# A change to a kernel

A Trainium2 kernel in Tile for eight cores. Each change is traced through the code before it is run; then its result is given, and at the end why.

## The inputs

From the reference program:

~~~python
kernel_name = 'mk_prb_d2_jaxref_r4_7aa8d6'
~~~

The reference program's inputs, by name, type and shape, before any split over the cores:

~~~text
L0_attn_x: bfloat16 [2, 2048, 256]
L0_attn_w_qkv: bfloat16 [256, 768]
L0_attn_w_out: bfloat16 [256, 256]
L0_ffn_w1: bfloat16 [1024, 256]
L0_ffn_b1: bfloat16 [1024]
L0_ffn_w2: bfloat16 [256, 1024]
L0_ffn_b2: bfloat16 [256]
L1_attn_time_mix_k: bfloat16 [256]
L1_attn_time_mix_v: bfloat16 [256]
L1_attn_time_mix_r: bfloat16 [256]
L1_attn_W_k: bfloat16 [256, 256]
L1_attn_W_v: bfloat16 [256, 256]
L1_attn_W_r: bfloat16 [256, 256]
L1_attn_W_o: bfloat16 [256, 256]
L1_attn_time_decay: bfloat16 [256]
L1_attn_time_first: bfloat16 [256]
L1_ffn_router: bfloat16 [256, 8]
L1_ffn_experts_gate: bfloat16 [8, 256, 128]
L1_ffn_experts_up: bfloat16 [8, 256, 128]
L1_ffn_experts_down: bfloat16 [8, 128, 256]
L1_ffn_shared_gate: bfloat16 [256, 256]
L1_ffn_shared_up: bfloat16 [256, 256]
L1_ffn_shared_down: bfloat16 [256, 256]
~~~

## The kernel

This version passes the check below.

~~~python
import numpy as np
import ml_dtypes
import concourse.bass as bass
import concourse.tile as tile
from concourse import mybir
F32 = mybir.dt.float32
BF = mybir.dt.bfloat16
I32 = mybir.dt.int32
ALU = mybir.AluOpType
ACTF = mybir.ActivationFunctionType
P = 128
NCH = 4
CH = 512
BLK = 128
HB = BLK + 1
SL = 130
GROUPS = [list(range(8))]
NEG = -1.0e30
ONES = float(np.array([1.0, 1.0], ml_dtypes.bfloat16).view(np.float32)[0])
def input_shard_spec():
    return {"L0_attn_x": ("core_a", None, None)}
def _tables():
    T, D = 2048, 16
    inv = 1.0 / (10000.0 ** (np.arange(0, D, 2, dtype=np.float32) / np.float32(D)))
    fr = np.outer(np.arange(T, dtype=np.float32), inv.astype(np.float32)).astype(np.float32)
    cos, sin = np.cos(fr).T, np.sin(fr).T
    c16 = np.repeat(cos, 2, axis=0)
    s16 = np.repeat(sin, 2, axis=0).copy()
    s16[0::2] *= -1.0
    tq = np.tile(np.concatenate([c16, s16], 0), (4, 1))
    tc_ = np.tile(c16, (8, 1))
    ts_ = np.tile(s16, (8, 1))
    return [np.ascontiguousarray(a).astype(ml_dtypes.bfloat16) for a in (tq, tc_, ts_)]
class CountedPE:
    def __init__(self, eng):
        self.eng, self.cols = eng, 0.0
    def matmul(self, out, lhsT, rhs, **kw):
        part = lhsT.partition_size() / 128.0 if out.partition_size() > 32 else 0.25
        self.cols += part * out.free_size()
        return self.eng.matmul(out, lhsT=lhsT, rhs=rhs, **kw)
    def transpose(self, out, src, ident):
        self.cols += out.free_size()
        return self.eng.transpose(out, src, ident)
def kernel(tc, ins, outs):
    nc = tc.nc
    out = outs[0]
    V, S, G, SY = nc.vector, nc.scalar, nc.gpsimd, nc.sync
    PE = CountedPE(nc.tensor)
    pid = nc.partition_id()
    grp = pid // 4
    j = pid % 4
    tq_d, tc_d, ts_d = [nc.inline_tensor(a, name=n) for a, n in zip(_tables(), ("ropeq", "ropec", "ropes"))]
    ident_np = np.eye(P, dtype=np.float32).astype(ml_dtypes.bfloat16)
    neg_np = np.tril(np.full((P, P), -30000.0, np.float32), -1).astype(ml_dtypes.bfloat16)
    cst_d = nc.inline_tensor(np.concatenate([ident_np, neg_np, np.ones((P, P), ml_dtypes.bfloat16) * ml_dtypes.bfloat16(1.0 / 256)], 1), name="cst")
    hm_np = np.ones((8, P, 4), np.float32)
    hm_np[0, :, 0] = 0.0
    hm_np[4, :, 0] = 0.0
    hm_d = nc.inline_tensor(hm_np, name="hmask")
    x = ins["L0_attn_x"][0]
    from contextlib import ExitStack
    ctx = ExitStack()
    with ctx:
        cp = ctx.enter_context(tc.sbuf_pool(name="const", bufs=1))
        wk = ctx.enter_context(tc.sbuf_pool(name="work", bufs=2))
        pp = ctx.enter_context(tc.sbuf_pool(name="probs", bufs=5))
        ps_s = ctx.enter_context(tc.psum_pool(name="ps_s", bufs=2))
        ps_pv = ctx.enter_context(tc.psum_pool(name="ps_pv", bufs=1))
        ps_mm = ctx.enter_context(tc.psum_pool(name="ps_mm", bufs=3))
        def mm_tile():
            return ps_mm.tile([P, 512], F32, name="mm")
        def tr_tile():
            t = ps_mm.tile([P, 1024], BF, name="trp", tag="mm")
            return t
        ET = mybir.EngineType
        ctx.enter_context(tc.manual_schedule(engines={ET.PE, ET.Activation, ET.DVE, ET.Pool, ET.SP}))
        def after(inst, dep):
            tc.add_manual_dep(inst.ins if hasattr(inst, "ins") else inst, (dep.ins if hasattr(dep, "ins") else dep).name,
                              mybir.DependencyInfo(mybir.DependencyClass.Sync, mybir.DependencyReason.DATA), reason="order")
        xo = cp.tile([P, 4, 256], BF, name="xo")
        for c in range(4):
            (SY if c == 0 else G).dma_start(out=xo[:, c, :], in_=x[bass.ds(j * BLK + CH * c, BLK), :])
        cst = cp.tile([P, 3 * P], BF, name="cst")
        SY.dma_start(out=cst[:], in_=cst_d[:, :])
        ident, causal, onesm = cst[:, 0:P], cst[:, P:2 * P], cst[:, 2 * P:3 * P]
        wqkv = ins["L0_attn_w_qkv"]
        wraw = cp.tile([P, 2, 3, 64], BF, name="wraw")
        for s in range(3):
            S.dma_start(out=wraw[:, :, s, :], in_=wqkv.rearrange("(k p) c -> p k c", p=P)[:, :, bass.ds(j * 64 + 256 * s, 64)])
        tq = cp.tile([P, 2048], BF, name="tq")
        tcos = cp.tile([P, 2048], BF, name="tcos")
        tsin = cp.tile([P, 2048], BF, name="tsin")
        def rope_load(c):
            for d, t in ((tq_d, tq), (tc_d, tcos), (ts_d, tsin)):
                SY.dma_start(out=t[:, CH * c:CH * (c + 1)], in_=d[:, CH * c:CH * (c + 1)])
        rope_load(0)
        w1n = cp.tile([P, 8, 256], BF, name="w1n")
        def mid_loads(dep):
            after(SY.dma_start(out=w1n[:], in_=ins["L0_ffn_w1"].rearrange("(n p) d -> p n d", p=P)), dep)
            rope_load(1)
        w2n = cp.tile([P, 2, 1024], BF, name="w2n")
        xh = cp.tile([4, 256], BF, name="xh")
        hm = cp.tile([P, 4], F32, name="hm")
        vecb = cp.tile([P, 24], BF, name="vecb")
        vec = cp.tile([P, 24], F32, name="vec")
        wn = cp.tile([P, 4, 2, 256], BF, name="wn")
        wout = cp.tile([P, 4, 256], BF, name="wout")
        gate = cp.tile([P, 2, 8, P], BF, name="gate")
        up = cp.tile([P, 2, 8, P], BF, name="up")
        down = cp.tile([P, 8, 256], BF, name="down")
        sgu = cp.tile([P, 2, 2, 256], BF, name="sgu")
        sdown = cp.tile([P, 2, 256], BF, name="sdown")
        rout = cp.tile([P, 2, 8], BF, name="rout")
        rout32 = cp.tile([P, 2, 8], F32, name="rout32")
        b1, b2 = vec[:, 0:8], vec[:, 8:10]
        mixv = [vec[:, 10 + 2 * i:12 + 2 * i] for i in range(3)]
        wdec, ufirst = vec[:, 16:18], vec[:, 18:20]
        def mid2_loads(dep):
            after(SY.dma_start(out=w2n[:], in_=ins["L0_ffn_w2"].rearrange("(n p) d -> p n d", p=P)), dep)
            SY.dma_start(out=vecb[:, 0:8], in_=ins["L0_ffn_b1"].rearrange("(n p) -> p n", p=P))
            for i, n in enumerate(("L0_ffn_b2", "L1_attn_time_mix_k", "L1_attn_time_mix_v", "L1_attn_time_mix_r",
                                   "L1_attn_time_decay", "L1_attn_time_first")):
                SY.dma_start(out=vecb[:, 8 + 2 * i:10 + 2 * i], in_=ins[n].rearrange("(n p) -> p n", p=P))
            for i, n in enumerate(("W_k", "W_v", "W_r", "W_o")):
                SY.dma_start(out=wn[:, i, :, :], in_=ins["L1_attn_" + n].rearrange("(n p) d -> p n d", p=P))
            SY.dma_start(out=xh[0:1, :], in_=x[bass.ds((j * BLK + 2047) % 2048, 1), :])
            for c in range(1, 4):
                SY.dma_start(out=xh[c:c + 1, :], in_=x[bass.ds(j * BLK + (CH * c - 1), 1), :])
            for hh in range(4):
                SY.dma_start(out=wout[32 * hh:32 * hh + 16, :, :],
                             in_=ins["L0_attn_w_out"].rearrange("(g r) c -> r g c", r=64)[16 * hh:16 * hh + 16, :, :])
            rope_load(2)
        def late_loads(dep):
            after(SY.dma_start(out=hm[:], in_=hm_d[bass.ds(pid, 1), :, :].rearrange("a p f -> (a p) f")), dep)
            SY.dma_start(out=rout[:], in_=ins["L1_ffn_router"].rearrange("(k p) e -> p k e", p=P))
            for t, n in ((gate, "experts_gate"), (up, "experts_up")):
                for k in range(2):
                    SY.dma_start(out=t[:, k, :, :], in_=ins["L1_ffn_" + n][:, k * P:(k + 1) * P, :].rearrange("e p d -> p e d"))
            SY.dma_start(out=down[:], in_=ins["L1_ffn_experts_down"].rearrange("e p d -> p e d"))
            for i, n in enumerate(("shared_gate", "shared_up")):
                SY.dma_start(out=sgu[:, i, :, :], in_=ins["L1_ffn_" + n].rearrange("(k p) d -> p k d", p=P))
            SY.dma_start(out=sdown[:], in_=ins["L1_ffn_shared_down"].rearrange("(k p) d -> p k d", p=P))
            rope_load(3)
        def rsqrt(vin, shape, pool, nm):
            y = pool.tile(shape, F32, name=nm + "y")
            V.tensor_scalar(y[:], vin, 1e-5, None, op0=ALU.add)
            G.tensor_tensor(y[:], y[:], neg_half[:], op=ALU.pow)
            return y
        wqk = cp.tile([P, 2, 3, 4, 32], BF, name="wqk")
        def wqk_prep():
            for k in range(2):
                q4 = wraw[:, k, 0, :].rearrange("p (h d) -> p h d", d=16)
                k4 = wraw[:, k, 1, :].rearrange("p (h d) -> p h d", d=16)
                for dst, lo, src, sw in ((0, 0, q4, 0), (0, 16, q4, 1), (1, 0, k4, 0), (1, 16, k4, 0), (2, 0, k4, 1), (2, 16, k4, 1)):
                    o = wqk[:, k, dst, :, lo:lo + 16]
                    if sw:
                        G.tensor_copy(o[:, :, 0:16:2], src[:, :, 1:16:2])
                        V.tensor_copy(o[:, :, 1:16:2], src[:, :, 0:16:2])
                    else:
                        (V if lo == 0 else G).tensor_copy(o, src)
        qT = cp.tile([P, 2048], BF, name="qT")
        kTz = [cp.tile([P, 2048], BF, name=f"kT{i}") for i in range(2)]
        half_mask = cp.tile([P, 2], F32, name="half_mask")
        head_ones = cp.tile([P, 4], BF, name="head_ones")
        nrm = cp.tile([P, 4], F32, name="nrm")
        obuf = cp.tile([P, 4 * CH], BF, name="obuf")
        vv = cp.tile([P, 16, 4, 32], BF, name="vv")
        xs = [cp.tile([P, 2, P], BF, name=f"xs{c}") for c in range(4)]
        xg = [cp.tile([P, 8, 2, P], BF, name=f"xg{c}") for c in range(4)]
        xlast = cp.tile([P, 40, 2], BF, name="xlast")
        eps = cp.tile([P, 1], F32, name="eps")
        V.memset(eps[:], 1e-5)
        neg_half = cp.tile([P, 2], F32, name="neg_half")
        V.memset(neg_half[:], -0.5)
        def ownln(c0, c1, between=None):
            n_ = c1 - c0
            st = wk.tile([P, n_, 6], F32, name=f"st{c0}", bufs=1)
            mv = wk.tile([P, n_, 2], F32, name=f"mv{c0}", bufs=1)
            for n in range(n_):
                V.bn_stats(st[:, n, :], xo[:, c0 + n, :])
            for n in range(n_):
                V.bn_aggr(mv[:, n, :], st[:, n, :])
            rs = wk.tile([P, n_], F32, name=f"rs{c0}", bufs=1)
            S.activation(rs[:], mv[:, :, 1], ACTF.Sqrt, bias=eps[:])
            if between is not None:
                between()
            V.reciprocal(rs[:], rs[:])
            xn = wk.tile([P, n_, 256], BF, name=f"xn{c0}", bufs=1)
            for n in range(n_):
                V.tensor_scalar(xn[:, n, :], xo[:, c0 + n, :], mv[:, n, 0:1], rs[:, n:n + 1], op0=ALU.subtract, op1=ALU.mult)
            for n in range(n_):
                tp = tr_tile()
                for m in range(2):
                    PE.transpose(tp[:, m * P:(m + 1) * P], xn[:, n, m * P:(m + 1) * P], ident)
                last = S.copy(xs[c0 + n][:], tp[:, 0:256].rearrange("p (m t) -> p m t", m=2))
            return last
        def xgather(c):
            with tc.collective(replica_groups=GROUPS, shared_outs=[xg[c][:]], sems=1) as cc:
                (sem,) = cc.sems
                inc = cc.remote_dma_broadcast_einops(xg[c][:], xs[c][:], remote_sem=sem, repeat="R p k t -> S p R k t")
                cc.wait_inc(sem, inc, acquire=[xg[c][:]])
        def xlast_copy(c):
            return G.tensor_copy(xlast[:, 8 + 8 * c:16 + 8 * c, :], xg[c][:, :, :, P - 1])
        def prep(c):
            tcols = slice(CH * c, CH * (c + 1))
            def xr(k):
                return xg[c][:, bass.ds(grp * 4, 4), k, :]
            def proj(w):
                pt = mm_tile()
                for k in range(2):
                    PE.matmul(pt[:], lhsT=wqk[:, k, w, :, :].rearrange("p h d -> p (h d)"), rhs=xr(k), start=(k == 0), stop=(k == 1))
                return pt
            V.tensor_tensor(qT[:, tcols], proj(0)[:], tq[:, tcols], op=ALU.mult)
            sqq = wk.tile([P, 2, CH], BF, name="sqq", bufs=1)
            G.tensor_tensor(sqq[:, 0, :], qT[:, tcols], qT[:, tcols], op=ALU.mult)
            yield 1
            ka = wk.tile([P, CH], BF, name="ka", bufs=1)
            V.tensor_tensor(ka[:], proj(1)[:], tcos[:, tcols], op=ALU.mult)
            yield 1
            kb = wk.tile([P, CH], BF, name="kb", bufs=1)
            V.tensor_tensor(kb[:], proj(2)[:], tsin[:, tcols], op=ALU.mult)
            V.tensor_tensor(ka[:], ka[:], kb[:], op=ALU.add)
            G.tensor_tensor(sqq[:, 1, :], ka[:], ka[:], op=ALU.mult)
            for i in range(2):
                V.tensor_scalar(kTz[i][:, tcols], ka[:], half_mask[:, i:i + 1], None, op0=ALU.mult)
            yield 1
            pv = mm_tile()
            for n in range(4):
                for k in range(2):
                    PE.matmul(pv[:, n * 64:(n + 1) * 64], lhsT=xg[c][:, bass.ds(grp * 4 + n, 1), k, :].rearrange("p a t -> p (a t)"), rhs=wraw[:, k, 2, :],
                              start=(k == 0), stop=(k == 1))
            V.tensor_copy(vv[:, 4 * c:4 * c + 4, :, 0:16], pv[:, 0:256].rearrange("p (n h d) -> p n h d", n=4, h=4))
            yield 1
            for i in range(2):
                for n in range(4):
                    PE.matmul(pv[:, 256 + 16 * i + 4 * n:260 + 16 * i + 4 * n], lhsT=sqq[:, i, n * P:(n + 1) * P], rhs=head_ones[:],
                              start=True, stop=True, skip_group_check=True)
            V.tensor_reduce(nrm[:, c:c + 1], pv[:, 256:288], axis=mybir.AxisListType.X, op=ALU.max)
            yield 1
        osend = [cp.tile([P, 8, SL], BF, name=f"osend{i}") for i in range(2)]
        ohalo = cp.tile([P, 1], BF, name="ohalo")
        V.memset(ohalo[:], 0.0)
        recvs = [cp.tile([P, 8, SL], BF, name=f"recv{i}") for i in range(3)]
        pvts = {}
        def qk(c, kb, hp):
            r = kb - 4 * c
            qs = 128 * r if r > 0 else 0
            n = 512 - qs
            sc = ps_s.tile([P, 2, 512], F32, name="sc")
            for h2 in range(2):
                rows = slice(64 * h2, 64 * h2 + 64)
                PE.matmul(sc[:, h2, 0:n], lhsT=kTz[hp][rows, kb * P:(kb + 1) * P],
                          rhs=qT[rows, CH * c + qs:CH * (c + 1)], start=True, stop=(r < 0), skip_group_check=True)
            if r >= 0:
                for h2 in range(2):
                    PE.matmul(sc[:, h2, 0:P], lhsT=ident, rhs=causal, start=False, stop=True, skip_group_check=True)
            pr = pp.tile([P, 2, 512], BF, name="pr")
            S.activation(pr[:, :, 0:n], sc[:, :, 0:n], ACTF.Exp, scale=0.25)
            return pr
        def pv_mm(c, kb, prs):
            r = kb - 4 * c
            qs = 128 * r if r > 0 else 0
            n = 512 - qs
            if kb == 0:
                pvts[c] = ps_pv.tile([P, 512], F32, name="pvt")
            pvt = pvts[c]
            for hp in range(2):
                for h2 in range(2):
                    h = hp + 2 * h2
                    PE.matmul(pvt[32 * h:32 * h + 32, qs:512], lhsT=vv[:, kb, h, :], rhs=prs[hp][:, h2, 0:n],
                              start=(kb == 0), stop=(kb == 4 * c + 3), skip_group_check=True)
        safe = {}
        def normalise(pvt, dst):
            ot = wk.tile([P, 16, 32], F32, name="ot", bufs=1)
            V.transpose(ot[:].rearrange("p b r -> p (b r)"), pvt[:])
            rc = wk.tile([P, 16], F32, name="rc")
            V.reciprocal(rc[:], ot[:, :, 16])
            yield 1
            V.tensor_tensor(on[:, :, 0:16], ot[:, :, 0:16], rc[:].unsqueeze(2).to_broadcast([P, 16, 16]), op=ALU.mult)
            V.transpose(dst, on[:].rearrange("p b r -> p (b r)"))
        def norm(c):
            slot = CH * (c % 2)
            yield from normalise(pvts[c], obuf[:, slot:slot + CH])
            yield 1
            os_ = osend[c % 2]
            own = os_[:, bass.ds(grp * 4, 4), :]
            off = slot if c < 2 else safe["flag"] * (2 * CH) + slot
            ob = obuf[:, slot:slot + CH] if c < 2 else obuf[:, bass.ds(off, CH)]
            V.tensor_copy(own[:, :, 1:HB], ob.rearrange("p (s t) -> p s t", s=4))
            V.tensor_copy(own[:, 1:4, 0:1], ob.rearrange("p (s t) -> p s t", s=4)[:, 0:3, P - 1:P])
            V.tensor_copy(own[:, 0:1, 0:1], ohalo[:].unsqueeze(1))
            V.tensor_copy(ohalo[:], obuf[:, slot + 511:slot + 512] if c < 2 else obuf[:, bass.ds(off + 511, 1)])
            rv = recvs[c % 3]
            with tc.collective(replica_groups=GROUPS, shared_outs=[rv[:]], sems=1) as cc:
                (sem,) = cc.sems
                inc = cc.remote_dma_broadcast_einops(rv[:], os_[:], remote_sem=sem, rearrange="R p S t -> S p R t")
                cc.wait_inc(sem, inc, acquire=[rv[:]])
            yield 1
        def guard_flag():
            ind = wk.tile([P, 1], BF, name="ind", bufs=1)
            mx = wk.tile([P, 1], F32, name="gmx", bufs=1)
            V.tensor_reduce(mx[:], nrm[:], axis=mybir.AxisListType.X, op=ALU.max)
            V.tensor_scalar(ind[:], mx[:], 240.0, None, op0=ALU.is_gt)
            pt = mm_tile()
            PE.matmul(pt[0:1, 0:1], lhsT=ind[:], rhs=head_sum[:], start=True, stop=True)
            fl = wk.tile([1, 1], I32, name="fl", bufs=1)
            V.tensor_scalar(fl[:], pt[0:1, 0:1], 1.0, None, op0=ALU.min)
            safe["flag"] = nc.values_load(fl[0:1, 0:1], engines=[ET.PE, ET.Activation, ET.DVE, ET.Pool, ET.SP], min_val=0, max_val=1)
        def safe_attention():
            pr = xg[0][:].rearrange("p a k t -> p (a k t)")
            prT = xg[1][:].rearrange("p a k t -> p (a k) t")
            for c in range(4):
                pvt = ps_pv.tile([P, 512], F32, name="pvt")
                for qb in range(4):
                    g = 4 * c + qb
                    nk = g + 1
                    for h in range(4):
                        hp, rows = h % 2, slice(64 * (h // 2), 64 * (h // 2) + 64)
                        tiles = []
                        for s in range((nk + 3) // 4):
                            if s % 2 == 0:
                                tiles.append(ps_s.tile([P, 2, 512], F32, name="sc"))
                            n = min(512, nk * P - 512 * s)
                            last = s == (nk - 1) // 4
                            PE.matmul(tiles[-1][:, s % 2, 0:n], lhsT=qT[rows, g * P:(g + 1) * P], rhs=kTz[hp][rows, 512 * s:512 * s + n],
                                      start=True, stop=not last, skip_group_check=True)
                            if last:
                                PE.matmul(tiles[-1][:, s % 2, n - P:n], lhsT=causal, rhs=ident, start=False, stop=True, skip_group_check=True)
                        m = wk.tile([P, 4], F32, name="rowmax")
                        flat = []
                        for i, t in enumerate(tiles):
                            flat.append(t[:].rearrange("p b n -> p (b n)")[:, 0:min(1024, nk * P - 1024 * i)])
                            V.tensor_reduce(m[:, i:i + 1], flat[-1], axis=mybir.AxisListType.X, op=ALU.max)
                        if len(tiles) == 2:
                            V.tensor_tensor(m[:, 0:1], m[:, 0:1], m[:, 1:2], op=ALU.max)
                        V.tensor_scalar(m[:, 2:3], m[:, 0:1], -0.25, None, op0=ALU.mult)
                        for i, f in enumerate(flat):
                            S.activation(pr[:, 1024 * i:1024 * i + f.free_size()], f, ACTF.Exp, scale=0.25, bias=m[:, 2:3])
                        for b0 in range(0, nk, 8):
                            tp = tr_tile()
                            nb = min(8, nk - b0)
                            for b in range(nb):
                                PE.transpose(tp[:, b * P:(b + 1) * P], pr[:, (b0 + b) * P:(b0 + b + 1) * P], ident)
                            V.tensor_copy(prT[:, b0:b0 + nb, :].rearrange("p a t -> p (a t)"), tp[:, 0:nb * P])
                        for kb in range(nk):
                            PE.matmul(pvt[32 * h:32 * h + 32, qb * P:(qb + 1) * P], lhsT=vv[:, kb, h, :], rhs=prT[:, kb, :],
                                      start=(kb == 0), stop=(kb == nk - 1), skip_group_check=True)
                for _ in normalise(pvt, obuf[:, CH * c:CH * (c + 1)]):
                    pass
        def guard():
            with tc.If(safe["flag"] > 0):
                safe_attention()
        w1T = cp.tile([P, 2, 1024], BF, name="w1T")
        w2T = cp.tile([P, 8, 256], BF, name="w2T")
        hg = wk.tile([P, 8, 2, 2 * HB], BF, name="hg", bufs=1)
        al1 = cp.tile([P, 8], F32, name="al1")
        wAB = cp.tile([P, 3, 2, 2, 256], BF, name="wAB")
        woT = cp.tile([P, 2, 256], BF, name="woT")
        woc = cp.tile([P, 4, 256], BF, name="woc")
        fb = cp.tile([P, 2, 4, HB], F32, name="fb")
        fbc = cp.tile([P, 2, 4, HB], F32, name="fbc")
        wdec_rep = cp.tile([P, 2, P], F32, name="wdec_rep")
        w128 = cp.tile([P, 2, 4], F32, name="w128")
        wcum = cp.tile([P, 2, P], F32, name="wcum")
        uwc = cp.tile([P, 8], F32, name="uwc")
        on = cp.tile([P, 16, 32], BF, name="on")
        al2 = cp.tile([P, 2], F32, name="al2")
        om = cp.tile([P, 6], F32, name="om")
        rsum = cp.tile([P, 4], F32, name="rsum")
        fbb = cp.tile([P, 2, 4, HB], BF, name="fbb")
        def memsets():
            zero = lambda t: G.memset(t.bitcast(F32), 0.0)
            zero(osend[0][:])
            zero(osend[1][:])
            zero(wout[:])
            G.memset(vv[:, :, :, 16:32].bitcast(F32), ONES)
            G.memset(xlast[:, 0:8, :], 0.0)
            G.memset(head_ones[:], 0.0)
            for h in range(4):
                G.memset(head_ones[32 * h:32 * h + 32, h:h + 1], 1.0)
            for i in range(2):
                for h in range(4):
                    G.memset(half_mask[32 * h:32 * h + 32, i:i + 1], float(h % 2 == i))
            G.memset(on[:, :, 16:32], 0.0)
        def memsets2():
            dep = G.memset(zz[:], 0.0)
            G.memset(pcar[:], NEG)
            G.memset(qcar[:], 0.0)
            for i in range(2):
                G.memset(qls[i][:, :, 0:1], 0.0)
                G.memset(qas[i][:, :, 0:1], 1.0)
            return dep
        sg1, sg2 = hg[:].rearrange("p m h t -> p (m h t)")[:, 0:2048].rearrange("p (n d) -> p n d", n=8), w2n
        def abs_mean(dst, src, n, step, size):
            for i in range(0, n, step):
                V.tensor_reduce(dst[:, i:i + step], src[:, i:i + step, :], axis=mybir.AxisListType.X, op=ALU.add, apply_absolute_value=True)
                yield 1
            G.tensor_scalar(dst[:], dst[:], 1.0 / size, None, op0=ALU.mult)
        def wprep():
            for m in range(2):
                tp = tr_tile()
                for n in range(8):
                    PE.transpose(tp[:, n * P:(n + 1) * P], sg1[:, n, m * P:(m + 1) * P], ident)
                V.tensor_copy(w1T[:, m, :], tp[:])
                yield 1
            yield from abs_mean(al2, w2n, 2, 1, 1024)
            S.activation(sg2[:], w2n[:], ACTF.Sign)
            yield 1
            for n in range(2):
                tp = tr_tile()
                for kk in range(8):
                    PE.transpose(tp[:, kk * P:(kk + 1) * P], sg2[:, n, kk * P:(kk + 1) * P], ident)
                V.tensor_copy(w2T[:, :, n * P:(n + 1) * P], tp[:].rearrange("p (k d) -> p k d", k=8))
                yield 1
        def wprep2():
            consts()
            yield 1
            for i in range(4):
                tp = tr_tile()
                for m in range(2):
                    for n in range(2):
                        PE.transpose(tp[:, m * 256 + n * P:m * 256 + (n + 1) * P], wn[:, i, n, m * P:(m + 1) * P], ident)
                for m in range(2):
                    src = tp[:, m * 256:(m + 1) * 256]
                    if i == 3:
                        V.tensor_scalar(woT[:, m, :], src, 0.5 / (1.0 + 1e-9), None, op0=ALU.mult)
                    else:
                        V.tensor_scalar(wAB[:, i, 0, m, :], src, mixv[i][:, m:m + 1], None, op0=ALU.mult)
                        V.tensor_scalar(wAB[:, i, 1, m, :], src, om[:, 2 * i + m:2 * i + m + 1], None, op0=ALU.mult)
                yield 1
            for g in range(0, 4, 2):
                V.tensor_reduce(rsum[:, g:g + 2], wout[:, g:g + 2, :], axis=mybir.AxisListType.X, op=ALU.add)
                yield 1
            V.tensor_scalar(rsum[:], rsum[:], 1.0 / 256, None, op0=ALU.mult)
            for g in range(4):
                V.tensor_scalar(woc[:, g, :], wout[:, g, :], rsum[:, g:g + 1], None, op0=ALU.subtract)
            for m in range(2):
                V.tensor_tensor_scan(wcum[:, m, :], wdec_rep[:, m, :], zz[:], 0.0, op0=ALU.add, op1=ALU.add)
            G.tensor_copy(rout32[:], rout[:])
            G.tensor_scalar(sdown[:], sdown[:], 0.5, None, op0=ALU.mult)
            yield 1
        def consts():
            G.tensor_copy(vec[:, 0:20], vecb[:, 0:20])
            for m in range(2):
                G.tensor_scalar(wdec_rep[:, m, :], zz[:], wdec[:, m:m + 1], None, op0=ALU.add)
            G.tensor_scalar(w128[:], wdec_rep[:, :, 0:4], 128.0, None, op0=ALU.mult)
            uw = wk.tile([P, 2], F32, name="uw", bufs=1)
            G.tensor_tensor(uw[:], wdec, ufirst, op=ALU.add)
            G.tensor_scalar(uwc[:, 0:2], uw[:], 30.0, None, op0=ALU.add)
            G.tensor_scalar(uwc[:, 2:4], uw[:], -30.0, None, op0=ALU.add)
            G.tensor_scalar(uwc[:, 4:6], uw[:], -0.5, None, op0=ALU.mult)
            G.tensor_scalar(uwc[:, 6:8], wdec, -1.0, None, op0=ALU.mult)
            G.tensor_scalar(om[:], vec[:, 10:16], -1.0, 1.0, op0=ALU.mult, op1=ALU.add)
        def ffn_in():
            for c in range(4):
                G.tensor_copy(xno[:, :, c, 1:HB], xs[c][:])
                G.tensor_copy(xno[:, :, c, 0:1], xlast[:, bass.ds(grp * 4 + (j + 3) % 4 + (j + 3) // 4 * 8 + 8 * c, 1), :].rearrange("p a k -> p k a"))
            yield 1
            for m in range(2):
                tp = tr_tile()
                for c in range(4):
                    PE.transpose(tp[:, c * P:(c + 1) * P], xo[:, c, m * P:(m + 1) * P], ident)
                PE.transpose(tp[:, 512:516], xh[:, m * P:(m + 1) * P], ident[0:4, 0:4])
                V.tensor_copy(xoT[:, m, :, 1:HB], tp[:, 0:512].rearrange("p (c t) -> p c t", c=4))
                V.tensor_copy(xoT[:, m, :, 0:1], tp[:, 512:516].unsqueeze(2))
                yield 1
        xno = wk.tile([P, 2, 4, HB], BF, name="xno", bufs=1)
        xoT = wk.tile([P, 2, 4, HB], BF, name="xoT", bufs=1)
        def ffn_hidden(m):
            if True:
                ph = ps_s.tile([P, 2, 512], F32, name="sc")
                for half in range(2):
                    for k in range(2):
                        PE.matmul(ph[:, half, 0:2 * HB], lhsT=w1T[:, k, m * P:(m + 1) * P],
                                  rhs=xno[:, k, 2 * half:2 * half + 2, :].rearrange("p c t -> p (c t)"), start=(k == 0), stop=(k == 1))
                S.activation(hg[:, m, :, :], ph[:, :, 0:2 * HB], ACTF.Gelu, bias=b1[:, m:m + 1], scale=al1[:, m:m + 1])
        def ffn_out():
            for half in range(2):
                for n in range(2):
                    pf = mm_tile()
                    for k in range(8):
                        PE.matmul(pf[:, 0:2 * HB], lhsT=w2T[:, k, n * P:(n + 1) * P], rhs=hg[:, k, half, :], start=(k == 0), stop=(k == 7))
                    V.scalar_tensor_tensor(fb[:, n, 2 * half:2 * half + 2, :].rearrange("p c t -> p (c t)"), pf[:, 0:2 * HB], al2[:, n:n + 1],
                                           xoT[:, n, 2 * half:2 * half + 2, :].rearrange("p c t -> p (c t)"), op0=ALU.mult, op1=ALU.add)
                    V.tensor_scalar(fbb[:, n, 2 * half:2 * half + 2, :].rearrange("p c t -> p (c t)"), fb[:, n, 2 * half:2 * half + 2, :].rearrange("p c t -> p (c t)"),
                                    b2[:, n:n + 1], None, op0=ALU.add)
                    yield 1
                pm = mm_tile()
                for n in range(2):
                    PE.matmul(pm[:, 0:2 * HB], lhsT=onesm, rhs=fbb[:, n, 2 * half:2 * half + 2, :].rearrange("p c t -> p (c t)"), start=(n == 0), stop=(n == 1))
                for n in range(2):
                    V.scalar_tensor_tensor(fbc[:, n, 2 * half:2 * half + 2, :].rearrange("p c t -> p (c t)"),
                                           fb[:, n, 2 * half:2 * half + 2, :].rearrange("p c t -> p (c t)"), b2[:, n:n + 1], pm[:, 0:2 * HB],
                                           op0=ALU.add, op1=ALU.subtract)
                yield 1
        pcar = cp.tile([P, 2, 1], F32, name="pcar")
        qcar = cp.tile([P, 2, 1], F32, name="qcar")
        zz = cp.tile([P, P], F32, name="zz")
        qls = [cp.tile([P, 2, P + 1], F32, name=f"ql{i}") for i in range(2)]
        qas = [cp.tile([P, 2, P + 1], F32, name=f"qa{i}") for i in range(2)]
        def exchange(src, shape, nm):
            dst = wk.tile([P, 8] + shape, F32, name=nm)
            with tc.collective(replica_groups=GROUPS, shared_outs=[dst[:]], sems=1) as cc:
                (sem,) = cc.sems
                inc = cc.remote_dma_broadcast_einops(dst[:], src[:], remote_sem=sem, repeat="R p f -> S p R f")
                cc.wait_inc(sem, inc, acquire=[dst[:]])
            return dst
        def piece(c):
            rv = recvs[c % 3]
            tail = c == 3
            ql, qa = qls[c % 2], qas[c % 2]
            E = V if tail else G
            def mm_tile():
                return ps_s.tile([P, 2, 512], F32, name="sc")[:, 0, :] if tail else ps_mm.tile([P, 512], F32, name="mm")[:]
            own = [rv[:, bass.ds(grp * 4 + r, 1), :].rearrange("p a t -> p (a t)") for r in range(4)]
            pa = mm_tile()
            for n in range(2):
                for r in range(4):
                    PE.matmul(pa[:, n * 256:n * 256 + HB], lhsT=woc[:, r, n * P:(n + 1) * P], rhs=own[r][:, 0:HB], start=(r == 0), stop=(r == 3))
            xc = wk.tile([P, 2, HB], F32, name="xc")
            V.tensor_tensor(xc[:], pa.rearrange("p (n t) -> p n t", n=2)[:, :, 0:HB], fbc[:, :, c, :], op=ALU.add)
            sq = wk.tile([P, 2, HB], BF, name="sq")
            V.tensor_tensor(sq[:], xc[:], xc[:], op=ALU.mult)
            yield 2
            pvr = mm_tile()
            for n in range(2):
                PE.matmul(pvr[:, 0:1], lhsT=sq[:, n, 1:HB], rhs=onesm[:, 0:1], start=(n == 0), stop=(n == 1))
            for n in range(2):
                PE.matmul(pvr[:, 1:2], lhsT=sq[:, n, 0:1].to_broadcast([P, P]), rhs=onesm[:, 0:1], start=(n == 0), stop=(n == 1))
            rs = rsqrt(pvr[:, 0:2], [P, 2], wk, "l1")
            rsh = wk.tile([P, 2], BF, name="rsh")
            G.tensor_copy(rsh[:, 0:1], rs[:, 0:1])
            G.tensor_tensor(rsh[:, 1:2], rs[:, 0:1], rsh[:, 0:1], op=ALU.subtract)
            yield 3
            prs = mm_tile()
            for i in range(2):
                PE.matmul(prs[:, 0:P], lhsT=rsh[:, i:i + 1].to_broadcast([P, P]), rhs=ident, start=(i == 0), stop=(i == 1))
            rsb = prs[:, 0:P].unsqueeze(1).to_broadcast([P, 2, P])
            xb = wk.tile([P, 2, HB], BF, name="xn1b")
            V.tensor_tensor(xb[:, :, 1:HB], xc[:, :, 1:HB], rsb, op=ALU.mult)
            if c == 0:
                V.tensor_scalar(xb[:, :, 0], xc[:, :, 0], rs[:, 1:2], hm[:, 0:1], op0=ALU.mult, op1=ALU.mult)
            else:
                V.tensor_scalar(xb[:, :, 0], xc[:, :, 0], rs[:, 1:2], None, op0=ALU.mult)
            xnf = wk.tile([P, 2, P], F32, name="xn1f")
            V.tensor_tensor(xnf[:], xc[:, :, 1:HB], rsb, op=ALU.mult)
            yield 2
            pkv = mm_tile()
            for i in range(3):
                if i == 2:
                    pr3 = mm_tile()
                for e in range(2):
                    o = pr3[:, e * P:(e + 1) * P] if i == 2 else pkv[:, (2 * i + e) * P:(2 * i + e + 1) * P]
                    first = True
                    for m in range(2):
                        for ab in range(2):
                            PE.matmul(o, lhsT=wAB[:, i, ab, m, e * P:(e + 1) * P],
                                      rhs=xb[:, m, (1 - ab):(1 - ab) + P], start=first, stop=(m == 1 and ab == 1))
                            first = False
                if i == 0:
                    yield 1
                if i == 1:
                    kv = wk.tile([P, 2, 2, P], F32, name="kv")
                    V.tensor_copy(kv[:].rearrange("p a e t -> p (a e t)"), pkv)
                    kk, v_ = kv[:, 0], kv[:, 1]
                    pl = wk.tile([P, 2, P + 1], F32, name="pl")
                    for m in range(2):
                        V.tensor_tensor_scan(pl[:, m, 1:], wdec_rep[:, m, :], kk[:, m, :], NEG, op0=ALU.add, op1=ALU.max)
                    pe_ = wk.tile([P, 2], F32, name="pend")
                    V.tensor_copy(pe_[:], pl[:, :, P])
                    pall = exchange(pe_, [2], "pall")
                    yield 1, "P"
            for m in range(2):
                PE.matmul(pr3[:, 256:264], lhsT=xnf[:, m, :], rhs=rout32[:, m, :], start=(m == 0), stop=(m == 1))
            rt = wk.tile([P, 2, P], F32, name="rt")
            S.activation(rt[:], pr3[:, 0:256].rearrange("p (e t) -> p e t", e=2), ACTF.Tanh, scale=0.5)
            lg = wk.tile([P, 8], F32, name="lg")
            V.tensor_copy(lg[:], pr3[:, 256:264])
            kw = wk.tile([P, 2, P], F32, name="kw", bufs=1)
            for m in range(2):
                V.tensor_scalar(kw[:, m, :], kk[:, m, :], uwc[:, 6 + m:7 + m], None, op0=ALU.add)
            acts = wk.tile([P, 10, P], BF, name="acts")
            def gu(g, which):
                units = list(range(4 * g, min(4 * g + 4, 10)))
                pt = mm_tile()
                for ui, u in enumerate(units):
                    for k in range(2):
                        lt = (gate, up)[which][:, k, u, :] if u < 8 else sgu[:, which, k, (u - 8) * P:(u - 7) * P]
                        PE.matmul(pt[:, ui * P:(ui + 1) * P], lhsT=lt, rhs=xb[:, k, 1:HB], start=(k == 0), stop=(k == 1))
                return pt
            def gate_act(g, pg):
                w = 512 if g < 2 else 256
                th = wk.tile([P, 512], BF, name="th")
                S.activation(th[:, 0:w], pg[:, 0:w], ACTF.Tanh, scale=0.5)
                s1 = wk.tile([P, 512], BF, name="s1")
                V.scalar_tensor_tensor(s1[:, 0:w], th[:, 0:w], 1.0, pg[:, 0:w], op0=ALU.add, op1=ALU.mult)
                return s1
            def up_act(g, s1, pu):
                w = 512 if g < 2 else 256
                units = list(range(4 * g, min(4 * g + 4, 10)))
                V.tensor_tensor(acts[:, units[0]:units[0] + len(units), :].rearrange("p e t -> p (e t)"), s1[:, 0:w], pu[:, 0:w], op=ALU.mult)
            yield 1
            t8 = wk.tile([P, 8], F32, name="t8")
            V.max(t8[:], lg[:])
            nm = wk.tile([P, 1], F32, name="nm")
            V.tensor_scalar(nm[:], t8[:, 0:1], -1.0, None, op0=ALU.mult)
            pg = gu(0, 0)
            yield 1
            ex = wk.tile([P, 8], F32, name="ex")
            sm = wk.tile([P, 1], F32, name="sm")
            S.activation(ex[:], lg[:], ACTF.Exp, bias=nm[:], accum_out=sm[:])
            s1 = gate_act(0, pg)
            pu = gu(0, 1)
            yield 1
            chain = wk.tile([P, 2, 5], F32, name="pchain")
            V.tensor_copy(chain[:, :, 0:1], pcar[:])
            for m in range(2):
                V.tensor_tensor_scan(chain[:, m, 1:5], w128[:, m, :], pall[:, bass.ds(grp * 4, 4), m], chain[:, m, 0:1], op0=ALU.add, op1=ALU.max)
            V.tensor_copy(pl[:, :, 0:1], chain[:, :, bass.ds(j, 1)])
            for m in range(2):
                V.scalar_tensor_tensor(pl[:, m, 1:P], wcum[:, m, 0:P - 1], pl[:, m, 0:1], pl[:, m, 1:P], op0=ALU.add, op1=ALU.max)
            d2 = wk.tile([P, 2, P], F32, name="d2", bufs=1)
            V.tensor_tensor(d2[:], pl[:, :, 0:P], kw[:], op=ALU.subtract)
            ee = wk.tile([P, 3, 2, P], F32, name="ee")
            V.tensor_scalar(ee[:, 0], d2[:], 0.0, -30.0, op0=ALU.min, op1=ALU.max)
            V.tensor_scalar(ee[:, 1], d2[:], 0.0, 30.0, op0=ALU.max, op1=ALU.min)
            sp, sn, th1 = ee[:, 0], ee[:, 1], ee[:, 2]
            for m in range(2):
                V.tensor_scalar(th1[:, m, :], d2[:, m, :], uwc[:, m:m + 1], uwc[:, 2 + m:3 + m], op0=ALU.min, op1=ALU.max)
            V.tensor_copy(pcar[:], chain[:, :, 4:5])
            marks[c].add("P")
            yield 2
            S.activation(ee[:, 0], ee[:, 0], ACTF.Exp)
            S.activation(ee[:, 1], ee[:, 1], ACTF.Exp, scale=-1.0)
            for m in range(2):
                S.activation(th1[:, m, :], th1[:, m, :], ACTF.Tanh, scale=0.5, bias=uwc[:, 4 + m:5 + m])
            up_act(0, s1, pu)
            pg = gu(1, 0)
            yield 2, "S"
            snv = wk.tile([P, 2, P], F32, name="snv", bufs=1)
            V.tensor_tensor(snv[:], sn, v_, op=ALU.mult)
            for m in range(2):
                V.tensor_tensor_scan(ql[:, m, 1:], sp[:, m, :], snv[:, m, :], 0.0, op0=ALU.mult, op1=ALU.add)
                V.tensor_tensor_scan(qa[:, m, 1:], sp[:, m, :], zz[:], 1.0, op0=ALU.mult, op1=ALU.add)
            qe = wk.tile([P, 4], F32, name="qe")
            V.tensor_copy(qe[:, 0:2], qa[:, :, P])
            V.tensor_copy(qe[:, 2:4], ql[:, :, P])
            qall = exchange(qe, [4], "qall")
            marks[c].add("S")
            yield 1
            s1 = gate_act(1, pg)
            pu = gu(1, 1)
            yield 1
            gg = wk.tile([P, 2, P], F32, name="gg")
            E.tensor_tensor(gg[:], ql[:, :, 0:P], v_, op=ALU.subtract)
            if tail:
                V.scalar_tensor_tensor(gg[:], th1, 1.0, gg[:], op0=ALU.add, op1=ALU.mult)
                V.scalar_tensor_tensor(gg[:], gg[:], 0.5, v_, op0=ALU.mult, op1=ALU.add)
                V.scalar_tensor_tensor(gg[:], rt[:], 1.0, gg[:], op0=ALU.add, op1=ALU.mult)
            else:
                G.tensor_scalar(th1, th1, 1.0, 0.5, op0=ALU.add, op1=ALU.mult)
                G.tensor_scalar(rt[:], rt[:], 1.0, None, op0=ALU.add)
                for a, op in ((th1, ALU.mult), (v_, ALU.add), (rt[:], ALU.mult)):
                    G.tensor_tensor(gg[:], gg[:], a, op=op)
            up_act(1, s1, pu)
            pg = gu(2, 0)
            yield 1
            V.reciprocal(sm[:], sm[:])
            cf = wk.tile([P, 8], F32, name="cf")
            V.scalar_tensor_tensor(cf[:], lg[:], t8[:, 1:2], ex[:], op0=ALU.is_ge, op1=ALU.mult)
            cfb = wk.tile([P, 8], BF, name="cfb")
            V.tensor_scalar(cfb[:], cf[:], sm[:], 0.5, op0=ALU.mult, op1=ALU.mult)
            hh = wk.tile([P, 2, P], F32, name="hh")
            if tail:
                V.scalar_tensor_tensor(hh[:], th1, 1.0, qa[:, :, 0:P], op0=ALU.add, op1=ALU.mult)
                V.scalar_tensor_tensor(hh[:], rt[:], 1.0, hh[:], op0=ALU.add, op1=ALU.mult)
            else:
                G.tensor_tensor(hh[:], th1, qa[:, :, 0:P], op=ALU.mult)
                G.tensor_tensor(hh[:], hh[:], rt[:], op=ALU.mult)
            s1 = gate_act(2, pg)
            pu = gu(2, 1)
            yield 1
            for hf in range(2):
                pc = mm_tile()
                for e4 in range(4):
                    e = hf * 4 + e4
                    PE.matmul(pc[:, e4 * P:(e4 + 1) * P], lhsT=cfb[:, e:e + 1].to_broadcast([P, P]), rhs=ident, start=True, stop=True)
                V.tensor_tensor(acts[:, 4 * hf:4 * hf + 4, :].rearrange("p e t -> p (e t)"), acts[:, 4 * hf:4 * hf + 4, :].rearrange("p e t -> p (e t)"), pc, op=ALU.mult)
                if hf == 0:
                    up_act(2, s1, pu)
                yield (1, "Q") if hf else 1
            qch = wk.tile([P, 2, 5], F32, name="qch")
            V.tensor_copy(qch[:, :, 0:1], qcar[:])
            for m in range(2):
                V.tensor_tensor_scan(qch[:, m, 1:5], qall[:, bass.ds(grp * 4, 4), m], qall[:, bass.ds(grp * 4, 4), 2 + m], qch[:, m, 0:1],
                                     op0=ALU.mult, op1=ALU.add)
            qi = wk.tile([P, 2, 1], F32, name="qi")
            V.tensor_scalar(qi[:], qch[:, :, bass.ds(j, 1)], 0.5 if tail else 1.0, None, op0=ALU.mult)
            y = wk.tile([P, 2, P], BF, name="y")
            for m in range(2):
                V.scalar_tensor_tensor(y[:, m, :], hh[:, m, :], qi[:, m, :], gg[:, m, :], op0=ALU.mult, op1=ALU.add)
            V.tensor_copy(qcar[:], qch[:, :, 4:5])
            marks[c].add("Q")
            yield 1
            po = mm_tile()
            for r in range(4):
                PE.matmul(po[:, 0:256], lhsT=own[r][:, 1:HB], rhs=wout[:, r, :], start=(r == 0), stop=False, skip_group_check=True)
            for k in range(2):
                PE.matmul(po[:, k * P:(k + 1) * P], lhsT=fbb[:, k, c, 1:HB], rhs=ident, start=False, stop=False, skip_group_check=True)
            yield 1
            for e in range(8):
                PE.matmul(po[:, 0:256], lhsT=acts[:, e, :], rhs=down[:, e, :], start=False, stop=False, skip_group_check=True)
                if e == 3:
                    yield 1
            yield 1
            for k in range(2):
                PE.matmul(po[:, 0:256], lhsT=acts[:, 8 + k, :], rhs=sdown[:, k, :], start=False, stop=False, skip_group_check=True)
            for k in range(2):
                PE.matmul(po[:, 0:256], lhsT=y[:, k, :], rhs=woT[:, k, :], start=False, stop=(k == 1), skip_group_check=True)
            fo = wk.tile([P, 256], BF, name="fo")
            V.tensor_copy(fo[:], po[:, 0:256])
            fall = wk.tile([P, 8, 256], BF, name="fall", bufs=1)
            with tc.collective(replica_groups=GROUPS, shared_outs=[fall[:]], sems=1) as cc:
                (sem,) = cc.sems
                inc = cc.remote_dma_broadcast_einops(fall[:], fo[:], remote_sem=sem, repeat="R p f -> S p R f")
                cc.wait_inc(sem, inc, acquire=[fall[:]])
            marks[c].add("E")
            for b in range(2):
                SY.dma_start(out=out[b, CH * c:CH * (c + 1), :].rearrange("(r p) f -> p r f", p=P), in_=fall[:, 4 * b:4 * b + 4, :])
            yield 1
        def run(*gens):
            for g in gens:
                for _ in g:
                    pass
        head_sum = cp.tile([P, 1], BF, name="head_sum")
        V.memset(head_sum[:], 1.0)
        wz = cp.tile([P, 512], BF, name="wz")
        V.memset(wz[:], 0.0)
        pwz = ps_pv.tile([P, 512], F32, name="pvt")
        def warm(n):
            for _ in range(n):
                PE.matmul(pwz[:], lhsT=wz[:, 0:P], rhs=wz[:], start=True, stop=True, skip_group_check=True)
        memsets()
        warm(8)
        dep0 = ownln(0, 1)
        mid_loads(dep0)
        xgather(0)
        warm(9)
        ownln(1, 4, wqk_prep)
        xgather(1)
        mid2_loads(memsets2())
        S.activation(sg1, w1n[:], ACTF.Sign)
        run(prep(0))
        HALF = 1.0
        marks = [set() for _ in range(4)]
        pcs = []
        clock = [0.0]
        active = []
        class Filler:
            def __init__(self, gen, chunk=None, after=None):
                self.gen, self.chunk, self.at, self.need, self.done, self.after = gen, chunk, clock[0], None, False, after
            def ready(self):
                if self.after is not None:
                    if not self.after.done:
                        return False
                    self.after, self.at = None, clock[0] + 3.0
                if self.at > clock[0] + 1e-6:
                    return False
                if self.chunk is not None and self.chunk >= 2 and "E" not in marks[self.chunk - 2]:
                    return False
                return self.need is None or self.chunk == 0 or self.need in marks[self.chunk - 1]
            def step(self):
                try:
                    d = next(self.gen)
                    d, self.need = d if isinstance(d, tuple) else (d, None)
                    self.at = clock[0] + d
                except StopIteration:
                    self.done = True
                    if self in active:
                        active.remove(self)
        def add(gen, chunk=None, after=None, front=False):
            f = Filler(gen, chunk, after)
            active.insert(0, f) if front else active.append(f)
            return f
        def pump(n=1):
            got = 0
            while got < n:
                for f in active:
                    if f.ready():
                        f.step()
                        if not f.done:
                            got += 1
                        break
                else:
                    return got
            return got
        def drain(fillers):
            for f in fillers:
                while not f.done:
                    f.step()
        def keep_busy():
            PE.cols = min(PE.cols - 850, 300)
            while PE.cols < -100.0:
                n = min(512, int(-PE.cols) // 64 * 64 + 64)
                PE.matmul(ps_mm.tile([P, 512], F32, name="mm")[:, 0:n], lhsT=wz[:, 0:P], rhs=wz[:, 0:n], start=True, stop=True, skip_group_check=True)
        prev = None
        must = {}
        for c in range(4):
            if c == 0:
                must[0] = add(prep(1))
                fal = add(abs_mean(al1, w1n, 8, 4, 256))
                fw = add(wprep())
            elif c == 1:
                fi = add(ffn_in())
                fi.at = clock[0] + 4.0
                w2 = add(wprep2())
                must[1] = add(prep(2))
                must[1].at = clock[0] + 4.0
                must[2] = add(prep(3))
                must[2].at = clock[0] + 6.0
            for kb in range(4 * c + 4):
                if (c, kb) == (1, 4):
                    drain([fal, fi, fw])
                    for m in range(8):
                        ffn_hidden(m)
                        clock[0] += HALF
                        pump(1)
                    fo_ = add(ffn_out(), front=True)
                prs = [qk(c, kb, 0)]
                clock[0] += HALF
                pump(1)
                keep_busy()
                prs.append(qk(c, kb, 1))
                if prev is not None:
                    pv_mm(*prev)
                    if prev[0] != c:
                        if c == 1:
                            xgather(2)
                            xgather(3)
                        nf = add(norm(c - 1), front=True)
                        nf.step()
                        if c == 1:
                            nf.step()
                            active.remove(nf)
                            nf0 = nf
                        if c == 2:
                            guard_flag()
                            nf.step()
                            guard()
                            drain([nf0, nf, fo_])
                            pcs.append(add(piece(0), 0))
                        if c >= 2:
                            pcs.append(add(piece(c - 1), c - 1, nf))
                if (c, kb) == (1, 1):
                    for i in range(4):
                        dep = xlast_copy(i)
                    late_loads(dep)
                prev = (c, kb, prs)
                clock[0] += HALF
                pump(2)
                keep_busy()
            if c in must:
                drain([must[c]])
            if c == 1:
                drain([w2, must[2]])
        pv_mm(*prev)
        run(norm(3))
        while "E" not in marks[1]:
            clock[0] += HALF
            pump(1)
        pcs.append(add(piece(3), 3, front=True))
        while active:
            clock[0] += HALF
            pump(1)
~~~

## The check

Each version is built for the chip and then run in the instruction-level simulator with its race detector on. The run must end, and the outputs must be finite and agree with the reference within bounds. A version can fail by a data race, a semaphore race, a deadlock, NaN or inf, wrong values, a read of memory that it has not written, or a refusal by the build. The simulator fills memory that was never written with NaN and refuses most reads of bytes that still belong to an earlier tile. Tile gives a tile its slot at its first write; tiles of one tag take their slots in the order in which the code first writes them, while other ready work may be reordered; a deadlock over slots is found when the kernel is built.

## Change 1, to the kernel above

~~~diff
--- before.py
+++ after.py
@@ -843,14 +843,14 @@
                             nf.step()
                             active.remove(nf)
                             nf0 = nf
-                        if c == 2:
-                            guard_flag()
-                            nf.step()
-                            guard()
-                            drain([nf0, nf, fo_])
-                            pcs.append(add(piece(0), 0))
-                        if c >= 2:
+                        if c >= 3:
                             pcs.append(add(piece(c - 1), c - 1, nf))
+                if (c, kb) == (2, 1):
+                    guard()
+                    drain([nf0, nf, fo_])
+                    for i in range(2):
+                        pcs.append(add(piece(i), i))
+                        pcs[i].at = clock[0] + 4.0 + 2 * i
                 if (c, kb) == (1, 1):
                     for i in range(4):
                         dep = xlast_copy(i)
@@ -863,6 +863,7 @@
                 drain([must[c]])
             if c == 1:
                 drain([w2, must[2]])
+                guard_flag()
         pv_mm(*prev)
         run(norm(3))
         while "E" not in marks[1]:
~~~

### Trace

1. The diff, hunk by hunk.
   - Hunk 1a removes, from the `prev[0] != c` branch at c = 2: `guard_flag()`, the second `nf.step()`, `guard()`, `drain([nf0, nf, fo_])` and the adding of `piece(0)`.
   - Hunk 1b narrows `if c >= 2` to `if c >= 3`, so only `piece(2)` is added there with `after=nf`.
   - Hunk 1c adds a block at (c, kb) == (2, 1): `guard()`, the drain, then `piece(0)` and `piece(1)` with start times 4 and 6 clock units later. Through `guard()` it touches tags `pvt`, `sc`, `mm`, `rowmax`, `ot` and `rc`, and the buffers `obuf`, `xg[0]`, `xg[1]` and `on`.
   - Hunk 2 moves `guard_flag()` to the end of the c = 1 trip. It touches `nrm`, `ind`, `gmx`, `fl`, one `mm` tile and the flag register.

2. Hunk 2: is all of `nrm` written before `V.tensor_reduce(mx[:], nrm[:], ...)`? Column 0 comes from `run(prep(0))`. Column 1 comes from `prep(1)`, drained by `drain([must[c]])` at c = 0. Column 2 comes from `prep(2)`, drained at c = 1. Column 3 comes from `prep(3)`, drained by `drain([w2, must[2]])`, the line just above the new call. `head_sum` is set by `V.memset(head_sum[:], 1.0)` before the loop. All four columns precede the read, so the flag is well formed.

3. Is `safe["flag"]` set before each use? `guard()` reads it at (2, 1), and `norm(c)` reads it only for c >= 2, that is `norm(2)` at c = 3 and `norm(3)` after the loop. All are later than the end of c = 1. The name exists in time.

4. Hunk 1a: where does `norm(1)` stand when the new block runs? At (2, 0), after `pv_mm(1, 7, ...)`, `nf = add(norm(c - 1), front=True)` and one `nf.step()` run at clock T. That step issues `V.transpose(ot..., pvt[:])` and the reciprocal, and sets `at` to T + 1. The clock goes to T + 0.5, and `pump(2)` finds nf not ready. At (2, 1), after `qk(2, 1, 0)`, the clock is T + 1.0 and `pump(1)` finds nf first in `active`. The second step then writes `on` and `obuf[:, 512:1024]` and yields. So the removed explicit `nf.step()` is replaced by the pump, and `obuf` slot 1 is written before `guard()`, as the safe path needs. The order of `obuf` writes holds.

5. What else runs at (2, 1) before the new block? The body does `prs.append(qk(c, kb, 1))` and then `if prev is not None: pv_mm(*prev)`. Here `prev` is (2, 0, prs). In `pv_mm`, `kb == 0` holds, so `pvts[c] = ps_pv.tile([P, 512], F32, name="pvt")` makes the tile for c = 2, and four matmuls write it with `start=True` and `stop=False` (since `stop=(kb == 4 * c + 3)`, which is kb == 11). Only then does `if (c, kb) == (2, 1): guard()` follow. In the earlier form `guard()` came at (2, 0), after `pv_mm(1, 7)` and the transpose reading `pvts[1]`, and before any write of `pvts[2]`.

6. How many slots has tag `pvt`? `ps_pv = ctx.enter_context(tc.psum_pool(name="ps_pv", bufs=1))`: one. Bank arithmetic: `sc` takes 2 × 4 KiB = 4 banks, `pvt` 1 bank, `mm` 3 × 2 KiB = 3 banks, 8 in total. No spare bank exists. The holders of the slot in code order are `pwz`, `pvts[0]`, `pvts[1]`, `pvts[2]`.
   - `pvts[1]` frees after the transpose in step 4, so `pvts[2]` takes the slot at its first matmul at (2, 1).
   - `safe_attention()` then asks four times, once per c: `pvt = ps_pv.tile([P, 512], F32, name="pvt")`, first written by the matmul into `pvt[32 * h:32 * h + 32, qb * P:(qb + 1) * P]`.

7. When can `pvts[2]` give the slot up? Its remaining accesses are `pv_mm(2, 1)` through `pv_mm(2, 11)`, issued at (2, 2) to (2, 11) and then (3, 0), and the transpose in `norm(2)` at c = 3, kb = 0. All of them come after `guard()` in the code. The release depends on all accessors, so it waits for `norm(2)`'s transpose. The safe path's first `pvt` write waits for that release.

8. Can the later accesses be pulled ahead of the `If`, or the `If` be delayed past them? The engines are under `tc.manual_schedule(engines={ET.PE, ET.Activation, ET.DVE, ET.Pool, ET.SP})`, and the `If` is scheduled as a unit that outside instructions cannot enter. Independently of that, `normalise` writes `ot` with `bufs=1` in both the safe path and `norm(2)`. Tiles of one tag are first written in code order, so `norm(2)`'s `ot` follows the safe path's `ot`. Writing `norm(2)`'s `ot` is the very transpose that would release `pvts[2]`. The cycle closes: the safe `pvt` needs the release of `pvts[2]`, that needs `norm(2)`'s transpose into `ot`, that needs the safe path's `ot`, and that reads the safe `pvt`.

9. Does a zero flag avoid this? The flag is a run-time register, and `with tc.If(safe["flag"] > 0)` traces its body at build. Slots are allotted for the body whichever branch would run, so the cycle does not depend on the data.

10. Could `sc` or `mm` tiles be trapped in the same way? Both `sc` tiles of (2, 1) have been read by their `S.activation(pr[...], sc[...], ACTF.Exp)` before the block, so they can be released. The `mm` tiles of `ffn_out` are finished inside each step between yields. These tags are clear; `pvt` is the only trapped one.

11. The remaining places, briefly. `piece(0)` and `piece(1)` are added after `drain([nf0, nf, fo_])`, so `recvs[0]`, `recvs[1]`, `fbc` and `fbb` have their writers issued earlier in the code. `pcs[i].at` indexes a list holding exactly those two. `piece(2)` with `after=nf` at c = 3 gets `norm(2)`'s filler. The scratch `xg[0]` and `xg[1]` had their last readers in `prep` and `xlast_copy`, before c = 2. Nothing here fails before the slot cycle.

12. Weighing. The only fault found is the single `pvt` slot: `pvts[2]` is half accumulated when the safe path demands four tiles from a one-slot tag, and its release lies behind the safe path. It is independent of data and timing, and is met while building. The forecast is a deadlock over slots.

Verdict before the run: it deadlocks (chance of passing: 4 in 100).

### Result

The version deadlocked.

~~~text
concourse.bass_interp.DeadlockException: Deadlock detected!
Tile pvt_1042 (needed by I-1041, BassTileConditionalBlock from kernel.py::351) is waiting for a slot of tag 'pvt' (without tag= or offset=, a tile's tag is its name) of pool 'ps_pv' (bufs=1); all of that tag's slots are held by pvt_1036.
If the tiles on a line above must be live at the same time, raise bufs= for their tag or give some of them another tag.
Core 0, ins I-3022, InstTensorCopy from kernel.py::289 deadlocked waiting for instruction I-1272, InstStreamTranspose from kernel.py::280 to complete in instruction I-3022
Core 0, ins I-3022, InstTensorCopy from kernel.py::289 deadlocked waiting for instruction I-1041, BassTileConditionalBlock from kernel.py::351 to start in instruction I-3022
Core 0, ins I-3023, InstTensorCopy from kernel.py::290 deadlocked waiting for instruction I-3022, InstTensorCopy from kernel.py::289 to complete in instruction I-3023
Core 0, ins I-3023, InstTensorCopy from kernel.py::290 deadlocked waiting for instruction I-1272, InstStreamTranspose from kernel.py::280 to complete in instruction I-3023
Core 0, ins I-3024, InstTensorCopy from kernel.py::291 deadlocked waiting for instruction I-3022, InstTensorCopy from kernel.py::289 to complete in instruction I-3024
Core 0, ins I-3024, InstTensorCopy from kernel.py::291 deadlocked waiting for instruction I-3023, InstTensorCopy from kernel.py::290 to complete in instruction I-3024
Core 0, ins I-3025, InstTensorCopy from kernel.py::292 deadlocked waiting for instruction I-3024, InstTensorCopy from kernel.py::291 to complete in instruction I-3025
Core 0, ins I-3025, InstTensorCopy from kernel.py::292 deadlocked waiting for instruction I-1272, InstStreamTranspose from kernel.py::280 to complete in instruction I-3025
Core 0, ins I-3026, InstRemoteDMABroadcastHostgenTriggerAnt from kernel.py::294 deadlocked waiting for instruction I-1041, BassTileConditionalBlock from kernel.py::351 to start in instruction I-3026
[cut]
~~~

## Trying a fix

Steps 6 to 9 found it: `pvt_1042`, needed by the conditional block I-1041 of line 351, is the safe path's tile; the holder `pvt_1036` is likely `pvts[2]`. Here the guard is put before `pv_mm(2, 0)`. `HALF = 1.0` also lets `norm(1)` overtake `norm(0)` on `ohalo`; hold it too.

~~~diff
--- before.py
+++ after.py
@@ -832,4 +832,10 @@
                 keep_busy()
                 prs.append(qk(c, kb, 1))
+                if (c, kb) == (2, 1):
+                    guard()
+                    drain([nf0, nf, fo_])
+                    for i in range(2):
+                        pcs.append(add(piece(i), i))
+                        pcs[i].at = clock[0] + 4.0 + 2 * i
                 if prev is not None:
                     pv_mm(*prev)
@@ -840,16 +846,11 @@
                         nf = add(norm(c - 1), front=True)
                         nf.step()
-                        if c == 1:
+                        if c in (1, 2):
                             nf.step()
                             active.remove(nf)
+                        if c == 1:
                             nf0 = nf
                         if c >= 3:
                             pcs.append(add(piece(c - 1), c - 1, nf))
-                if (c, kb) == (2, 1):
-                    guard()
-                    drain([nf0, nf, fo_])
-                    for i in range(2):
-                        pcs.append(add(piece(i), i))
-                        pcs[i].at = clock[0] + 4.0 + 2 * i
                 if (c, kb) == (1, 1):
                     for i in range(4):
~~~

At the new place `pvts[1]` has been transposed and `pvts[2]` is unwritten, so the one `pvt` slot is free. Holding `norm(1)` after its second step keeps its copies behind the guard and behind `norm(0)`, which supplies `ohalo`. Both `sc` tiles have been read, and four of five `pr` slots are held. The risk is closer interleaving of `piece(0)` and `piece(1)` over three `mm` slots; each keeps one across yields, so a pass is likely. Chance of passing: 88 in 100.

The patched version passed the check.

The pass confirms that the slot cycle is gone; it was not run on a chip. The patch cures the fault for the check and keeps the guard at (2, 1), giving up only `pv_mm(2, 0)` and the send of `norm(1)` ahead of it. The hold on `norm(1)` follows from the code, but no run tested that hunk alone. The pass does not show that the safe arm executed.

## Why change 1 failed

The deciding rule is that a tile keeps its slot until its last accessor, and that a conditional block is given slots for its body's tiles at build, whatever value the flag has. The one slot comes from `bufs=1` on `ps_pv`. In the first kernel `guard()` ran after `pvts[1]` had been transposed and before any `pvts[2]` existed.

On a chip. The build stops while the instructions are being ordered, so no program exists and nothing reaches a chip.

The trace in hindsight. The forecast was right. Step 4 is false in its timing: the code sets `HALF = 1.0`, so the clock reaches T + 1 and `pump(2)` at (2, 0) already runs the second step of `norm(1)`. `pump(1)` at (2, 1) then runs its third step, so chunk 1 is copied out of `obuf` and its send is issued before `guard()`, and `ohalo` is read before the third step of `norm(0)` writes it. Steps 4, 11 and 12 miss this reordering. That `obuf` slot 1 is written before `guard()` still holds. The reordering has no part in the slot cycle, and the patched version removes it by taking `norm(1)` out of `active` until the drain. Steps 5 to 7 decided the case. The recount holds: 4 banks for `sc`, 1 for `pvt`, 3 for `mm`, 8 in all, and eleven later `pv_mm` calls, (2, 1) to (2, 11).

The result bears out step 9: the conditional block itself waits for the slot at build. Step 8's second route through `ot` is not named in the printed message; the wait for `pvt` is.

To carry over. When a block that allocates tiles is moved in a software-pipelined loop, list which tiles hold the slots of each tag that the block uses at the new place, and whether the last access to each of them comes before or after the block; the block needs enough slots whose tiles are finished before it. Tiles inside an `If` count even when the branch would not be taken. Recount the clock as well: a step issued by hand before the move may be issued by the pump after it, ahead of a step that it depends on.
